# A change to a kernel

A Trainium2 kernel in Tile. Each change is traced through the code before it is run; then its result is given, and at the end why.

## The inputs

From the reference program:

~~~python
kernel_name = 'mk_conv_attn_hybrid_d2_conv_nchw128_14e81c'
~~~

The reference program's inputs, by name, type and shape:

~~~text
x: float32 [2, 128, 64, 64]
L0_conv_g1: float32 [128]
L0_conv_be1: float32 [128]
L0_conv_g2: float32 [128]
L0_conv_be2: float32 [128]
L0_conv_g3: float32 [128]
L0_conv_be3: float32 [128]
L0_conv_g4: float32 [128]
L0_conv_be4: float32 [128]
L0_conv_qkv_w: float32 [384, 128]
L0_conv_qkv_b: float32 [384]
L0_conv_rpb: float32 [4, 13, 13]
L0_conv_proj_w: float32 [128, 128]
L0_conv_proj_b: float32 [128]
L0_conv_w1: float32 [128, 128]
L0_conv_bl1: float32 [128]
L0_conv_w2: float32 [128, 128]
L0_conv_bl2: float32 [128]
L0_conv_w3: float32 [128, 128]
L0_conv_bl3: float32 [128]
L1_ffn_sigma: float32 [16]
L1_ffn_phi: float32 [4096, 16]
L1_ffn_M_u: float32 [4, 3, 128, 128]
L1_ffn_M_phi_plus: float32 [4, 16, 128, 128]
L1_ffn_M_phi_minus: float32 [4, 16, 128, 128]
L1_ffn_log_weights: float32 [4]
L1_ffn_gumbel: float32 [4]
~~~

## The kernel

This version passes the check below. Parts that the changes do not touch are left out, as marked.

~~~python
from contextlib import ExitStack
import concourse.bass as bass
import concourse.tile as tile
from concourse import mybir
from concourse.masks import make_identity
from concourse._compat import with_exitstack
F32 = mybir.dt.float32
AF = mybir.ActivationFunctionType
ALU = mybir.AluOpType
AX = mybir.AxisListType
PSUM = bass.MemoryType.PSUM
P = 128
NB = 2
T = 4096
TH = T // 2
NT = T // P
GW = 64
HEADS, DH, KW = 4, 32, 7
KF = 16
NBR = 4
MASKED = -1.0e30
DIAG = -1.0e6
QSCALE = DH ** -0.5
ASCALE = P ** -0.5
# ... lines 25 to 27 left out
RPW = 70
QT, WN, NTAB = 8, 14, 20
KEYS, HK = WN * WN, WN * WN // 2
TILES = (0, 7, 1, 2, 3, 4, 5, 6)
BAND = QT * GW
RPR = NTAB + 2
RLEN = (NTAB - 1) * RPW + NTAB
PLAN = {
# ... lines 36 to 52 left out
PERIOD = 2300
FIRST = (
# ... lines 55 to 57 left out
PHW = P + TH
CB, FB, SG = 256, 8, 4
SB = CB // SG
NC = CB + SB
CHUNKS = (0, 1, 4, 5, 2, 3, 6, 7)
BINS = NC // 2
GB = 4
BC = 64
LG = 2 * FB
GROW = 4 * LG * KF
# ... lines 68 to 84 left out
):
    nc = tc.nc
    const = ctx.enter_context(tc.tile_pool(name="const", bufs=1))
    xp = ctx.enter_context(tc.tile_pool(name="xp", bufs=1))
    lnp = ctx.enter_context(tc.tile_pool(name="lnp", bufs=3))
    dram = ctx.enter_context(tc.tile_pool(name="dram", bufs=1, space=bass.MemoryType.DRAM))
    first_ = ExitStack()
    fp = first_.enter_context(tc.tile_pool(name="first", bufs=1))
    ap_ = ExitStack()
    tp0 = ap_.enter_context(tc.tile_pool(name="l1_t0", bufs=1, side="right"))
    xa = [xp.tile([P, T], F32, tag=f"xa{b}", name=f"xa{b}") for b in range(NB)]
# ... lines 96 to 98 left out
    tt, tok, cm = [None, None], [None, None], [None, None]
    tt[0] = tp0.tile([P, NT, P], F32, name="tt0")
    tok[0] = fp.tile([P, NT, P], F32, name="tok0")
    cm[0] = fp.tile([P, T], F32, name="cm0")
# ... lines 103 to 108 left out
    ident = const.tile([P, P], F32, name="ident")
    make_identity(nc, ident)
    flip = const.tile([QT * QT, 2, QT * QT], F32, name="flip")
# ... lines 112 to 116 left out
    ndiag = const.tile([P, P], F32, name="ndiag")
    nc.vector.tensor_scalar(ndiag, ident, DIAG, None, ALU.mult)
    ones = const.tile([1, P], F32, name="ones")
    nc.vector.memset(ones, 1.0)
    mhalf = const.tile([P, KF], F32, name="mhalf")
    nc.vector.memset(mhalf, -0.5)
    seg = const.tile([P, NBR], F32, name="seg")
    def rsqrt(dst, var, eps):
        nc.vector.tensor_scalar(dst, var, eps, None, ALU.add)
        nc.gpsimd.tensor_tensor(dst, dst, mhalf[:, : dst.shape[1]], ALU.pow)
    def ln_statistics(src):
        n = src.shape[1]
        st = lnp.tile([P, 4, 6], F32, tag="ln_st", name="ln_st")
        mv = lnp.tile([P, 4, 2], F32, tag="ln_mv", name="ln_mv")
        rs = lnp.tile([P, 4], F32, tag="ln_rs", name="ln_rs")
        for j in range(n):
            nc.vector.bn_stats(st[:, j, :], src[:, j, :])
            nc.vector.bn_aggr(mv[:, j, :], st[:, j, :])
        rsqrt(rs[:, :n], mv[:, :n, 1], 1e-5)
        return mv, rs
    def ln_apply(dst, src, stats):
        mv, rs = stats
        for j in range(src.shape[1]):
            nc.vector.tensor_scalar(
                dst[:, j, :], src[:, j, :], mv[:, j, 0:1], rs[:, j : j + 1], ALU.subtract, ALU.mult
            )
    def layernorm(dst, src):
        ln_apply(dst, src, ln_statistics(src))
    def transposed(ps, src):
        for j in range(src.shape[1]):
            nc.tensor.transpose(ps[:, j * P : (j + 1) * P], src[:, j, :], ident)
    def token_tiles(b, n0, pt):
        for j in range(4):
            ph, f = divmod(n0 + j, FB)
            par, h = divmod(ph, 2)
            t0 = h * TH + 2 * f + par
            nc.tensor.transpose(
                pt[:, j * P : (j + 1) * P], xa[b][:, t0 : t0 + 2 * FB * (P - 1) + 1 : 2 * FB], ident
            )
# ... lines 156 to 170 left out
    with l0a:
        wp = l0.enter_context(tc.tile_pool(name="l0_w", bufs=1))
        bp = l0.enter_context(tc.tile_pool(name="l0_band", bufs=1))
        mp = l0.enter_context(tc.tile_pool(name="l0_m", bufs=3))
        ls = l0.enter_context(tc.tile_pool(name="l0_ln", bufs=6))
        big = l0a.enter_context(tc.tile_pool(name="l0_big", bufs=1))
        ap = l0a.enter_context(tc.tile_pool(name="l0_att", bufs=2))
        sp = l0a.enter_context(tc.tile_pool(name="l0_s", bufs=2))
        ps_m = l0a.enter_context(tc.tile_pool(name="l0_ps_m", bufs=5, space=PSUM))
        ps_t = l0a.enter_context(tc.tile_pool(name="l0_ps_t", bufs=2, space=PSUM))
        ps_o = l0a.enter_context(tc.tile_pool(name="l0_ps_o", bufs=1, space=PSUM))
        vdram = l0a.enter_context(tc.tile_pool(name="l0_dram", bufs=1, space=bass.MemoryType.DRAM))
        rings = [(ps_m, "bank"), (ps_t, "tokens")]
        w_sb = wp.tile([P, 896], F32, name="w_sb")
        v_sb = wp.tile([P, 11], F32, name="v_sb")
        r_sb = wp.tile([1, 4, P], F32, name="r_sb")
        tab = big.tile([P, 6, HEADS, KEYS], F32, name="tab")
        def l0_bank(kind=0):
            pool, tag = rings[kind]
            return pool.tile([P, 512], F32, tag=tag, name="bank")
        def flipped(h):
            pb = l0_bank()
            nc.tensor.matmul(
                pb[:, 0 : NTAB * NTAB], lhsT=flip.rearrange("p a q -> p (a q)"),
                rhs=rev[h].rearrange("p (n w) -> p n w", w=RPW)[:, :, 0:NTAB], start=True, stop=True,
            )
            nc.scalar.copy(base[:, h].rearrange("p n m -> p (n m)"), pb[:, 0 : NTAB * NTAB])
        def table(ci, h, eng):
            n0 = (6, 0, 3)[ci // 2]
            for hp, m0 in ((slice(0, 64), 6), (slice(64, P), 0)) if ci % 2 == 0 else ((slice(0, P), 3),):
                eng.tensor_tensor(
                    tab[hp, ci, h].rearrange("p (n m) -> p n m", m=WN),
                    mask[hp, ci].rearrange("p (n m) -> p n m", m=WN),
                    base[hp, h, n0 : n0 + WN, m0 : m0 + WN], ALU.subtract,
                )
# ... lines 206 to 208 left out
        gavg = wp.tile([P, 32, 4], F32, name="gavg")
# ... lines 210 to 220 left out
        rpb = vdram.tile([(6 + HEADS * RPR) * RPW], F32, name="rpb")
# ... lines 222 to 228 left out
        cb = wp.tile([P, 5], F32, name="cb")
        C_Q, C_K, C_V, C_1, C_3 = range(5)
        add = wp.tile([P, 2, P], F32, name="add")
        wide, centre = tt[0][:, 0:2, :], tt[0][:, 2, :]
        NG = GW // QT
        order = [(b, g) for b in range(NB) for g in range(NG)]
        vd = [vdram.tile([GW, GW, P], F32, name=f"vd{b}") for b in range(NB)]
        kT = big.tile([P, T], F32, name="kT")
        kv = kT.rearrange("p (r c) -> p r c", c=GW)
        norms, wins = {}, {}
        def ordered(image, tiles):
            nat = image.rearrange("p (r c q) -> p c r q", r=QT, q=QT)
            til = tiles.rearrange("p (c r q) -> p c r q", r=QT, q=QT)
            return (nat[:, 0:8:7], til[:, 0:2]), (nat[:, 1:7], til[:, 2:8])
        def rows_of(g):
            return slice(g * BAND, (g + 1) * BAND)
        def corner(g, c):
            return tuple(min(max(QT * i - 3, 0), GW - WN) for i in (g, c))
        def to_tokens(src, kind=1):
            pt = l0_bank(kind)
            for j in range(4):
                nc.tensor.transpose(pt[:, j * P : (j + 1) * P], src[:, j * P : (j + 1) * P], ident)
            return pt
        def linear(lo, zT):
            pl = l0_bank()
            nc.tensor.matmul(pl, lhsT=wg[:, lo : lo + P], rhs=zT, start=True, stop=True)
            return pl
        def group_norm(b):
            xb = xa[b]
            gst = mp.tile([P, 8, 6], F32, tag="gst", name="gst", bufs=1)
            gmv = mp.tile([P, 2], F32, tag="gmv", name="gmv", bufs=1)
# ... lines 260 to 265 left out
            gm = mp.tile([P, 1], F32, tag="gm", name="gm", bufs=2)
            gv = mp.tile([P, 1], F32, tag="gv", name="gv", bufs=1)
# ... lines 268 to 276 left out
            grs = mp.tile([P, 1], F32, tag="grs", name="grs", bufs=2)
# ... lines 278 to 281 left out
        def piece(name):
            def keep(f):
                pieces[name] = f
            return keep
        def statistics_pieces(stage, src):
            @piece(stage + "bn")
            def _(t, b, g):
                st = ls.tile([P, 4, 6], F32, tag="ln_st", name="ln_st")
                mv = t[stage + "mv"] = ls.tile([P, 4, 2], F32, tag="ln_mv", name="ln_mv")
                for j in range(4):
                    nc.vector.bn_stats(st[:, j, :], t[src][:, j * P : (j + 1) * P])
                for j in range(4):
                    nc.vector.bn_aggr(mv[:, j, :], st[:, j, :])
            @piece(stage + "pw")
            def _(t, b, g):
                rs = t[stage + "rs"] = ls.tile([P, 4], F32, tag="ln_rs", name="ln_rs")
                nc.gpsimd.tensor_scalar(rs, t[stage + "mv"][:, :, 1], 1e-5, None, ALU.add)
                nc.gpsimd.tensor_tensor(rs, rs, mhalf[:, 0:4], ALU.pow)
        def norm_pieces(stage, src):
            statistics_pieces(stage, src)
            @piece(stage + "nb")
            def _(t, b, g):
                nb = t[stage + "nb"] = ls.tile([P, 4], F32, tag="ln_nb", name="ln_nb")
                nc.vector.scalar_tensor_tensor(nb, t[stage + "mv"][:, :, 0], -1.0, t[stage + "rs"], ALU.mult, ALU.mult)
            def z_of(t):
                if stage + "z" not in t:
                    t[stage + "z"] = mp.tile([P, 4, P], F32, tag="z", name="z")
                return t[stage + "z"]
            @piece(stage + "za")
            def _(t, b, g):
                z, rs, nb = z_of(t), t[stage + "rs"], t[stage + "nb"]
                for j in range(2):
                    nc.scalar.activation(
                        z[:, j, :], t[src][:, j * P : (j + 1) * P], AF.Identity,
                        bias=nb[:, j : j + 1], scale=rs[:, j : j + 1],
                    )
            @piece(stage + "zd")
            def _(t, b, g):
                z, rs, mv = z_of(t), t[stage + "rs"], t[stage + "mv"]
                for j in range(2, 4):
                    nc.vector.tensor_scalar(
                        z[:, j, :], t[src][:, j * P : (j + 1) * P], mv[:, j, 0:1], rs[:, j : j + 1],
                        ALU.subtract, ALU.mult,
                    )
            @piece(stage + "tr")
            def _(t, b, g):
                t[stage + "pz"] = l0_bank()
                transposed(t[stage + "pz"], z_of(t))
            @piece(stage + "zT")
            def _(t, b, g):
                t[stage + "zT"] = mp.tile([P, 512], F32, tag="zT", name="zT")
                nc.scalar.copy(t[stage + "zT"], t[stage + "pz"])
        @piece("p.xg")
        def _(t, b, g):
            gm, grs = norms[b]
            eng = nc.vector if b == 0 and g < 3 else nc.gpsimd
            t["xg"] = bp.tile([P, BAND], F32, tag="xg", name="xg", bufs=5)
            for nat, til in ordered(xa[b][:, rows_of(g)], t["xg"]):
                eng.tensor_scalar(til, nat, gm, grs, ALU.subtract, ALU.mult)
        @piece("p.tok")
        def _(t, b, g):
            t["ptok"] = to_tokens(t["xg"])
        norm_pieces("p.", "ptok")
        @piece("p.q")
        def _(t, b, g):
            t["pq"] = linear(W_QKV, t["p.zT"])
        @piece("p.qT")
        def _(t, b, g):
            t["qT"] = ap.tile([P, BAND], F32, tag="qT", name="qT", bufs=3)
            nc.scalar.activation(t["qT"], t["pq"], AF.Identity, bias=cb[:, 0:1], scale=-QSCALE)
        @piece("p.k")
        def _(t, b, g):
            t["pk"] = linear(W_QKV + P, t["p.zT"])
        @piece("p.kT")
        def _(t, b, g):
            for nat, til in ordered(kT[:, rows_of(g)], t["pk"]):
                nc.vector.tensor_scalar(nat, til, cb[:, 1:2], None, ALU.add)
        @piece("p.v")
        def _(t, b, g):
            pv = t["pv"] = l0_bank()
            for j in range(4):
                nc.tensor.matmul(
                    pv[:, j * P : (j + 1) * P], lhsT=t["p.zT"][:, j * P : (j + 1) * P],
                    rhs=wg[:, W_QKV + 2 * P : W_PROJ], start=True, stop=True,
                )
        @piece("p.vc")
        def _(t, b, g):
            v = ap.tile([P, 4, P], F32, tag="v", name="v")
            nc.scalar.copy(v.rearrange("p j c -> p (j c)"), t["pv"])
            for i, c in enumerate(TILES):
                nc.sync.dma_start(
                    out=vd[b][g * QT : (g + 1) * QT, c * QT : (c + 1) * QT, :],
                    in_=v[(i % 2) * 64 : (i % 2 + 1) * 64, i // 2, :],
                )
            if g:
                windows(b, g - 1)
            if g == NG - 1:
                windows(b, g)
        def windows(b, g):
            for u in range(4):
                vw = ap.tile([HK, 2, 2, P], F32, tag="vw", name="vw", bufs=6)
                for ab in range(2):
                    r0, c0 = corner(g, TILES[2 * u + ab])
                    for ch in range(2):
                        r1 = r0 + ch * WN // 2
                        nc.sync.dma_start(out=vw[:, ch, ab, :], in_=vd[b][r1 : r1 + WN // 2, c0 : c0 + WN, :])
                wins[b, g, u] = vw
        def unit_pieces(u):
            name = f"u{u}."
            @piece(name + "S")
            def _(t, b, g):
                t[name + "S"] = [l0_bank() for _ in range(HEADS)]
                for h in range(HEADS):
                    hp = slice(h * DH, (h + 1) * DH)
                    for ab in range(2):
                        r0, c0 = corner(g, TILES[2 * u + ab])
                        nc.tensor.matmul(
                            t[name + "S"][h][ab * 64 : (ab + 1) * 64, 0:KEYS].rearrange("p (r c) -> p r c", c=WN),
                            lhsT=t["qT"][hp, (2 * u + ab) * 64 : (2 * u + ab + 1) * 64],
                            rhs=kv[hp, r0 : r0 + WN, c0 : c0 + WN], start=True, stop=True,
                        )
            def head_pieces(h):
                @piece(f"{name}t{h}")
                def _(t, b, g):
                    ci = {0: 0, NG - 1: 2}.get(g, 4) + (u > 0)
                    if name + "p" not in t:
                        t[name + "p"] = sp.tile([P, HEADS, KEYS], F32, tag="p", name="p")
                        t[name + "mn"] = ls.tile([P, HEADS], F32, tag="mn", name="mn")
                    nc.vector.tensor_tensor_reduce(
                        t[name + "p"][:, h, :], t[name + "S"][h][:, 0:KEYS], tab[:, ci, h, :], 1.0, 3.0e38,
                        ALU.add, ALU.min, t[name + "mn"][:, h : h + 1],
                    )
                @piece(f"{name}e{h}")
                def _(t, b, g):
                    if "den" not in t:
                        t["den"] = ls.tile([P, 4, HEADS], F32, tag="den", name="den")
                    p = t[name + "p"][:, h, :]
                    nc.scalar.activation(
                        p, p, AF.Exp, bias=t[name + "mn"][:, h : h + 1], scale=-1.0,
                        accum_out=t["den"][:, u, h : h + 1],
                    )
            for h in range(HEADS):
                head_pieces(h)
            def half_pieces(ch):
                @piece(f"{name}T{ch}")
                def _(t, b, g):
                    pt = t[f"{name}T{ch}"] = l0_bank()
                    for h in range(HEADS):
                        nc.tensor.transpose(
                            pt[0:HK, h * P : (h + 1) * P], t[name + "p"][:, h, ch * HK : (ch + 1) * HK], ident
                        )
                @piece(f"{name}c{ch}")
                def _(t, b, g):
                    pT = t[f"{name}c{ch}"] = sp.tile([HK, 512], F32, tag=f"pT{ch}", name="pT")
                    (nc.vector.tensor_copy if ch and u % 2 == 0 else nc.scalar.copy)(pT, t[f"{name}T{ch}"][0:HK])
# ... lines 437 to 439 left out
            def _(t, b, g):
                if "po" not in t:
                    t["po"] = ps_o.tile([P, 4, P], F32, tag="po", name="po")
# ... lines 443 to 455 left out
        def _(t, b, g):
            t["rden"] = ls.tile([P, 4 * HEADS], F32, tag="rden", name="rden")
            nc.vector.reciprocal(t["rden"], t["den"].rearrange("p u h -> p (u h)"))
        @piece("r.rb")
        def _(t, b, g):
            t["rb"] = ap.tile([P, 4 * HEADS, DH], F32, tag="rb", name="rb", bufs=1)
            nc.gpsimd.tensor_copy(t["rb"], t["rden"].unsqueeze(2).to_broadcast([P, 4 * HEADS, DH]))
        @piece("r.rdT")
        def _(t, b, g):
            t["pr"] = to_tokens(t["rb"].rearrange("p a d -> p (a d)"), 0)
        @piece("r.c")
        def _(t, b, g):
            t["rdT"] = ap.tile([P, BAND], F32, tag="rdT", name="rdT", bufs=1)
            nc.scalar.copy(t["rdT"], t["pr"])
        @piece("r.att")
        def _(t, b, g):
            t["att"] = bp.tile([P, BAND], F32, tag="att", name="att", bufs=1)
            nc.vector.tensor_tensor(t["att"], t["po"].rearrange("p u q -> p (u q)"), t["rdT"], ALU.mult)
        @piece("t.proj")
        def _(t, b, g):
            pt = t["pp"] = l0_bank(1)
            for j in range(4):
                nc.tensor.matmul(
                    pt[:, j * P : (j + 1) * P], lhsT=t["att"][:, j * P : (j + 1) * P],
                    rhs=wg[:, W_PROJ : W_PROJ + P], start=True, stop=True,
                )
        def added(i):
            return add[:, i : i + 1, :].to_broadcast([P, 4, P])
        @piece("t.pb")
        def _(t, b, g):
            t["x1"] = bp.tile([P, 512], F32, tag="x1", name="x1", bufs=2)
            nc.vector.tensor_tensor(
                t["x1"].rearrange("p (j c) -> p j c", c=P), t["pp"].rearrange("p (j c) -> p j c", c=P), added(0), ALU.add
            )
        norm_pieces("t1.", "x1")
        @piece("t.w1")
        def _(t, b, g):
            t["p1"] = linear(W_1, t["t1.zT"])
        @piece("t.x2")
        def _(t, b, g):
            t["x2"] = bp.tile([P, BAND], F32, tag="x2", name="x2", bufs=4)
            nc.vector.scalar_tensor_tensor(t["x2"], t["p1"], cb[:, C_1 : C_1 + 1], t["xg"], ALU.add, ALU.add)
        @piece("t.tx")
        def _(t, b, g):
            t["px"] = to_tokens(t["x2"])
        statistics_pieces("t2.", "px")
        @piece("t.add")
        def _(t, b, g):
            nc.gpsimd.tensor_scalar(t["x2"], t["x2"], cb[:, C_3 : C_3 + 1], None, ALU.add)
            for nat, til in ordered(xa[b][:, rows_of(g)], t["x2"]):
                nc.gpsimd.tensor_tensor(til, til, nat, ALU.add)
        @piece("t.w2")
        def _(t, b, g):
            t["p2"] = l0_bank()
            for j in range(4):
                nc.tensor.matmul(
                    t["p2"][:, j * P : (j + 1) * P], lhsT=t["x2"][:, j * P : (j + 1) * P], rhs=wg[:, W_2:W_3],
                    start=True, stop=True,
                )
        @piece("t.y")
        def _(t, b, g):
            t["y"] = bp.tile([P, 512], F32, tag="y", name="y", bufs=2)
            for j in range(4):
                js = slice(j * P, (j + 1) * P)
                nc.vector.scalar_tensor_tensor(
                    t["y"][:, js], t["p2"][:, js], t["t2.rs"][:, j : j + 1], add[:, 1, :], ALU.mult, ALU.add
                )
        @piece("t.yr")
        def _(t, b, g):
            nc.gpsimd.tensor_scalar(t["y"], t["y"], 0.0, None, ALU.max)
        norm_pieces("t3.", "y")
        @piece("t.w3")
        def _(t, b, g):
            t["p3"] = linear(W_3, t["t3.zT"])
        @piece("t.fin")
        def _(t, b, g):
            for (nat, til), (_, tx) in zip(ordered(xa[b][:, rows_of(g)], t["p3"]), ordered(xa[b][:, rows_of(g)], t["x2"])):
                nc.vector.tensor_tensor(nat, til, tx, ALU.add)
        halves = [n0 for h in range(2) for n0 in range(0, NT, 4) if n0 // FB % 2 == h]
        @piece("k.a")
        def _(t, b, g):
            t["n0"] = halves[g]
            t["ka"] = l0_bank()
            token_tiles(0, t["n0"], t["ka"])
        @piece("k.tt")
        def _(t, b, g):
            nc.scalar.copy(tt[0][:, t["n0"] : t["n0"] + 4, :].rearrange("p j c -> p (j c)"), t["ka"])
        @piece("k.bn")
        def _(t, b, g):
            st = ls.tile([P, 4, 6], F32, tag="ln_st", name="ln_st")
            mv = t["kmv"] = ls.tile([P, 4, 2], F32, tag="kmv", name="kmv", bufs=2)
            for j in range(4):
                nc.vector.bn_stats(st[:, j, :], tt[0][:, t["n0"] + j, :])
            for j in range(4):
                nc.vector.bn_aggr(mv[:, j, :], st[:, j, :])
        @piece("k.pw")
        def _(t, b, g):
            rs = t["krs"] = ls.tile([P, 4], F32, tag="krs", name="krs", bufs=2)
            nc.gpsimd.tensor_scalar(rs, t["kmv"][:, :, 1], 1e-5, None, ALU.add)
            nc.gpsimd.tensor_tensor(rs, rs, mhalf[:, 0:4], ALU.pow)
        @piece("k.z")
        def _(t, b, g):
            for j in range(4):
                nc.gpsimd.tensor_scalar(
                    tok[0][:, t["n0"] + j, :], tt[0][:, t["n0"] + j, :], t["kmv"][:, j, 0:1], t["krs"][:, j : j + 1],
                    ALU.subtract, ALU.mult,
                )
        @piece("k.b")
        def _(t, b, g):
            t["kb"] = l0_bank()
            transposed(t["kb"], tok[0][:, t["n0"] : t["n0"] + 4, :])
        @piece("k.cm")
        def _(t, b, g):
            nc.scalar.copy(cm[0][:, t["n0"] * P : (t["n0"] + 4) * P], t["kb"])
        def products_(pb, i, lo, be, row):
            nc.tensor.matmul(
                pb[:, i : i + 1], lhsT=w_sb[:, lo : lo + P], rhs=v_sb[:, be : be + 1], start=True, stop=row is None
            )
            if row is not None:
                nc.tensor.matmul(pb[:, i : i + 1], lhsT=r_sb[:, row, :], rhs=ones[:, 0:1], start=False, stop=True)
        def gains(lo, hi, g):
            nc.vector.tensor_scalar(wg[:, lo:hi], w_sb[:, lo:hi], v_sb[:, g : g + 1], None, ALU.mult)
        made = {}
        def weights():
            pb = made["w"] = l0_bank()
            for i, lo, be, row in (
                (C_Q, W_QKV, V_BE1, None), (C_K, W_QKV + P, V_BE1, None), (C_V, W_QKV + 2 * P, V_BE1, R_VB),
            ):
                products_(pb, i, lo, be, row)
        def weights_kept():
            pb = made["w"]
            nc.vector.tensor_tensor(cb[:, C_Q : C_K + 1], pb[:, C_Q : C_K + 1], v_sb[:, V_QB : V_KB + 1], ALU.add)
            nc.vector.tensor_copy(cb[:, C_V : C_V + 1], pb[:, C_V : C_V + 1])
            gains(W_QKV, W_PROJ, V_G1)
            nc.vector.tensor_scalar(cb[:, 0:1], cb[:, 0:1], -QSCALE, None, ALU.mult)
# ... lines 591 to 622 left out
        def second():
            for c in range(4):
                nc.gpsimd.dma_start(out=xa[1][:, c * 1024 : (c + 1) * 1024], in_=xin[1, :, c * 1024 : (c + 1) * 1024])
# ... lines 626 to 644 left out
        held = (
            ("r.att", "t.proj", 1), ("t.pb", "t1.za", 2), ("t.pb", "t1.zd", 2), ("t.x2", "t.fin", 4),
            ("t.y", "t3.za", 2), ("t.y", "t3.zd", 2),
        )
        mine = [[e[2] for e in events if e[1] == k and e[2][:1] in ("r", "t") and e[2] != "t.add"] for k in bands]
        def rest(k, n):
            while n and n < len(mine[k]) and mine[k][n - 1] not in free:
                n += 1
            return n
# ... lines 654 to 665 left out
        for at, k, name, f in events:
# ... lines 667 to 674 left out
        engines = mybir.EngineType
        with tc.manual_schedule(engines={engines.PE, engines.DVE, engines.Activation, engines.Pool}):
            for f in now:
                f()
    t_in, t_filter, t_out = _transforms()
    us = dram.tile([BINS, 2, SG, FB, NB, 2, P], F32, name="us")
    gs = dram.tile([BINS, 2, SG, GROW], F32, name="gs")
    with ap_:
        tp = ap_.enter_context(tc.tile_pool(name="l1_t", bufs=1, side="right"))
        ep = ap_.enter_context(tc.tile_pool(name="l1_e", bufs=8, side="right"))
        sp = ap_.enter_context(tc.tile_pool(name="l1_s", bufs=2, side="right"))
        ps_o = ap_.enter_context(tc.tile_pool(name="l1_ps_o", bufs=1, space=PSUM))
        ps_m = ap_.enter_context(tc.tile_pool(name="l1_ps_m", bufs=6, space=PSUM))
        def bank():
            return ps_m.tile([P, 512], F32, tag="bank", name="bank")
        mu = tp.tile([P, 3, P], F32, name="mu")
        tr = tp.tile([P, 2, NC], F32, name="tr")
        nc.sync.dma_start(out=tr, in_=nc.inline_tensor(t_in, "t_in").ap().rearrange("(h p) c -> p h c", p=P))
        sg = tp.tile([P, KF], F32, name="sg")
        wt = tp.tile([P, NBR], F32, name="wt")
        one = tp.tile([P, 512], F32, name="one")
        nc.gpsimd.memset(one, 1.0)
        zc = tp.tile([P, 2, TH + 1], F32, name="zc")
        nc.gpsimd.memset(zc[:, :, 0:1], 0.0)
        def attention(b, fill):
            part = sp.tile([P, NT, 8], F32, tag="part", name="part", bufs=1)
            pairs = [(a, c) for a in range(8) for c in range(a, 8)]
            chunk = lambda a: slice(CHUNKS[a] * 512, (CHUNKS[a] + 1) * 512)
            def weights(a, c, k):
                n = 4 * CHUNKS[a] + k
                ps = bank()
                nc.tensor.matmul(
                    ps, lhsT=cm[b][:, n * P : (n + 1) * P], rhs=cm[b][:, chunk(c)], start=True, stop=True
                )
                if a == c:
                    ks = slice(k * P, (k + 1) * P)
                    nc.vector.tensor_tensor(ps[:, ks], ps[:, ks], ndiag, ALU.add)
                e = ep.tile([P, 512], F32, tag="e", name="e")
                nc.scalar.activation(e, ps, AF.Exp, bias=0.0, scale=ASCALE, accum_out=part[:, n, c : c + 1])
                return e
            def turned(a, c, m, es):
                pt = bank()
                for k in range(4):
                    nc.tensor.transpose(pt[:, k * P : (k + 1) * P], es[k][:, m * P : (m + 1) * P], ident)
                et = ep.tile([P, 512], F32, tag="et", name="et", bufs=4)
                n = 4 * CHUNKS[c] + m
                nc.vector.tensor_tensor_reduce(
                    et, pt, one, 1.0, 0.0, ALU.mult, ALU.add, part[:, n, a : a + 1]
                )
                return et
            own = None
            def onto(a, n, e, first, last):
                nonlocal own
                if first:
                    own = ps_o.tile([P, 512], F32, tag="own", name="own")
                nc.tensor.matmul(own, lhsT=tok[b][:, n, :], rhs=e, start=first, stop=last)
                if last:
                    xs = xa[b][:, chunk(a)]
                    if a:
                        nc.vector.tensor_tensor(xs, own, xs, ALU.add)
                    else:
                        nc.vector.tensor_copy(xs, own)
                    fill(CHUNKS[a], part)
            late = []
            es = [weights(0, 0, k) for k in range(4)]
            for i, (a, c) in enumerate(pairs):
                following = pairs[i + 1] if i + 1 < len(pairs) else None
                coming = []
                if a != c:
                    other = ps_o.tile([P, 512], F32, tag="other", name="other")
                for k in range(0, 4, 2):
                    for j in (k, k + 1):
                        if following:
                            coming.append(weights(*following, j))
                        if a == c:
                            while late:
                                onto(*late.pop(0))
                            onto(a, 4 * CHUNKS[a] + j, es[j], j == 0, a == 7 and j == 3)
                        else:
                            nc.tensor.matmul(
                                other, lhsT=tok[b][:, 4 * CHUNKS[a] + j, :], rhs=es[j], start=(j == 0), stop=(j == 3)
                            )
                        if late:
                            onto(*late.pop(0))
                        fill()
                    if a != c:
                        for j in (k, k + 1):
                            late.append((a, 4 * CHUNKS[c] + j, turned(a, c, j, es), False, c == 7 and j == 3))
                if a != c:
                    xs = xa[b][:, chunk(c)]
                    if a:
                        nc.vector.tensor_tensor(xs, other, xs, ALU.add)
                    else:
                        nc.vector.tensor_copy(xs, other)
                es = coming
        def after(b, c, part):
            n0 = 4 * c
            ph, f0 = divmod(n0, FB)
            par, h = divmod(ph, 2)
            pt = bank()
            for j in range(4):
                nc.tensor.transpose(pt[:, j * P : (j + 1) * P], xa[b][:, (n0 + j) * P : (n0 + j + 1) * P], ident)
            rden = sp.tile([P, 4], F32, tag="rden", name="rden")
            nc.vector.tensor_reduce(rden, part[:, n0 : n0 + 4, :], AX.X, ALU.add)
            nc.vector.reciprocal(rden, rden)
            for j in range(4):
                nc.vector.scalar_tensor_tensor(
                    tt[b][:, n0 + j, :], pt[:, j * P : (j + 1) * P], rden[:, j : j + 1], tt[b][:, n0 + j, :],
                    ALU.mult, ALU.add,
                )
            yield
            z = sp.tile([P, 4, P], F32, tag="z4", name="z4")
            layernorm(z, tt[b][:, n0 : n0 + 4, :])
            yield
            yield True
            pt = bank()
            transposed(pt, z)
            s0 = 1 + h * (TH // 2)
# ... lines 793 to 798 left out
            def store(m0, q, src):
                nc.sync.dma_start(
                    out=us[m0 // 2 : (m0 + P) // 2, :, 2 * h + q, f0 : f0 + 4, b, par, :].rearrange(
                        "g r f d -> (g r) f d"
                    ),
                    in_=src.rearrange("p (f d) -> p f d", d=P),
                )
            for m0 in (0, P):
                for q in range(2):
                    rows_ = slice(q * SB, (q + 1) * SB)
                    pu = bank()
                    nc.tensor.matmul(pu, lhsT=tr[rows_, h, m0 : m0 + P], rhs=z2[rows_], start=True, stop=True)
                    ub = sp.tile([P, 512], F32, tag="ub", name="ub", bufs=3)
                    (nc.scalar.copy if q else nc.vector.tensor_copy)(ub, pu)
                    store(m0, q, ub)
                yield
            banks = [bank() for q in range(2)]
            for i in range(2):
                for q in range(2):
                    rows_ = slice(q * SB, (q + 1) * SB)
                    nc.tensor.matmul(
                        banks[q][i * 64 : (i + 1) * 64, 0:256], lhsT=tr[rows_, h, 2 * P : NC],
                        rhs=z2[rows_, i * 256 : (i + 1) * 256], start=True, stop=True,
                    )
            ub = sp.tile([P, 512], F32, tag="ub", name="ub", bufs=3)
            for q in range(2):
                (nc.scalar.copy if q else nc.vector.tensor_copy)(ub[:, q * 256 : (q + 1) * 256], banks[q][:, 0:256])
                for i in range(2):
                    nc.sync.dma_start(
                        out=us[P:, :, 2 * h + q, f0 + 2 * i : f0 + 2 * i + 2, b, par, :].rearrange("g r f d -> (g r) f d"),
                        in_=ub[i * 64 : (i + 1) * 64, q * 256 : (q + 1) * 256].rearrange("p (f d) -> p f d", d=P),
                    )
            yield
        def short_lags(b, h):
            for par in range(2):
                n0 = (par * 2 + h) * FB
                for f0 in range(0, FB, 4):
                    pt = bank()
                    transposed(pt, tt[b][:, n0 + f0 : n0 + f0 + 4, :])
                    nc.scalar.copy(xa[b][:, (n0 + f0) * P : (n0 + f0 + 4) * P], pt)
                    yield
                xv = xa[b][:, n0 * P : (n0 + FB) * P].rearrange("p (f c) -> p f c", f=FB)
                for c0 in range(0, P, 64):
                    py = bank()
                    for lag in range(3):
                        from_par = (par - lag) % 2
                        back = (lag - par + from_par) // 2
                        s0 = 1 + (h * P + c0) * FB - back
                        nc.tensor.matmul(
                            py, lhsT=mu[:, lag, :], rhs=zc[:, from_par, s0 : s0 + 512], start=(lag == 0), stop=(lag == 2)
                        )
                    pv = py.rearrange("p (c f) -> p f c", f=FB)
                    first = h == 0 and c0 == 0
                    for lo, hi, s in ((0, 32, 0), (32, 64, 1)) if first else ((0, 64, 2 + h),):
                        xs = xv[:, :, c0 + lo : c0 + hi]
                        nc.vector.scalar_tensor_tensor(
                            xs, pv[:, :, lo:hi], seg[:, s : s + 1], xs, ALU.mult, ALU.add
                        )
                    yield
        def branch_weights():
            lw = sp.tile([P, NBR], F32, tag="lw", name="lw")
            gu = sp.tile([P, NBR], F32, tag="gu", name="gu")
            nc.sync.dma_start(out=lw, in_=log_w.partition_broadcast(P))
            nc.sync.dma_start(out=gu, in_=gumbel.partition_broadcast(P))
            nc.sync.dma_start(out=sg, in_=sigma.partition_broadcast(P))
            yield
            quarter = sp.tile([P, KF], F32, tag="quarter", name="quarter")
            nc.gpsimd.memset(quarter, 0.25)
            nc.gpsimd.tensor_tensor(sg, sg, quarter, ALU.pow)
            z = sp.tile([P, NBR], F32, tag="z", name="z")
            nc.vector.tensor_tensor(z, lw, gu, ALU.add)
            m = sp.tile([P, 1], F32, tag="zm", name="zm")
            nc.vector.tensor_reduce(m, z, AX.X, ALU.max)
            nc.vector.tensor_scalar(z, z, m, None, ALU.subtract)
            ys = sp.tile([P, NBR], F32, tag="ys", name="ys")
            tot = sp.tile([P, 1], F32, tag="tot", name="tot")
            nc.scalar.activation(ys, z, AF.Exp, bias=0.0, scale=1.0, accum_out=tot)
            nc.vector.reciprocal(tot, tot)
            nc.vector.tensor_scalar(ys, ys, tot, None, ALU.mult)
            yield
            nc.vector.tensor_reduce(m, ys, AX.X, ALU.max)
            oh = sp.tile([P, NBR], F32, tag="oh", name="oh")
            nc.vector.tensor_scalar(oh, ys, m, None, ALU.is_equal)
            seen = sp.tile([P, NBR], F32, tag="seen", name="seen")
# ... lines 883 to 888 left out
            for j in range(NBR):
                nc.vector.tensor_copy(seg[:, j : j + 1], seen[:, NBR - 1 - j : NBR - j])
            nc.vector.tensor_tensor(wt, oh, ys, ALU.subtract)
            nc.vector.tensor_tensor(wt, wt, ys, ALU.add)
# ... lines 893 to 895 left out
        def mixed(dst, src):
            dst2 = dst.rearrange("p k e -> p (k e)")
            for i in range(NBR):
                st = sp.tile([P, 4, P], F32, tag="st", name="st")
                n = src.shape[1]
                nc.sync.dma_start(out=st[:, 0:n], in_=src[i].rearrange("k d e -> d k e"))
                st2 = st[:, 0:n].rearrange("p k e -> p (k e)")
                if i == 0:
                    nc.vector.tensor_scalar(dst2, st2, wt[:, 0:1], None, ALU.mult)
                else:
                    nc.vector.scalar_tensor_tensor(dst2, st2, wt[:, i : i + 1], dst2, ALU.mult, ALU.add)
        def filter_matrices(mpl, mmi):
            for k0 in range(0, KF, 4):
                for dst, src in ((mpl, m_plus), (mmi, m_minus)):
                    mixed(dst[:, k0 : k0 + 4, :], src[:, k0 : k0 + 4])
                    yield
                a, d = (m[:, k0 : k0 + 4, :].rearrange("p k e -> p (k e)") for m in (mpl, mmi))
                s = sp.tile([P, 512], F32, tag="st", name="mdiff")
                nc.vector.tensor_tensor(s, a, d, ALU.subtract)
                nc.vector.tensor_tensor(a, a, d, ALU.add)
                for k in range(4):
                    ks = slice(k * P, (k + 1) * P)
                    nc.vector.tensor_scalar(a[:, ks], a[:, ks], sg[:, k0 + k : k0 + k + 1], None, ALU.mult)
                    nc.vector.tensor_scalar(d[:, ks], s[:, ks], sg[:, k0 + k : k0 + k + 1], None, ALU.mult)
                yield
        def filters():
            fr = sp.tile([P, 2, 4 * BINS], F32, tag="fr", name="fr", bufs=1)
            nc.sync.dma_start(out=fr, in_=nc.inline_tensor(t_filter, "t_filter").ap().rearrange("(a p) c -> p a c", p=P))
            def lags(c0):
                pn = sp.tile([P, KF, 2, LG], F32, tag="st", name="pn")
                nc.sync.dma_start(
                    out=pn.rearrange("p k l f -> p (k l) f"),
                    in_=bass.AP(phi_pad.tensor, P - FB + c0 * FB, [[FB, P], [PHW, 2 * KF], [1, LG]]),
                )
                ph = sp.tile([P, 2, LG, KF], F32, tag="ph", name="ph", bufs=2)
                for l in range(2):
                    nc.vector.tensor_copy(ph[:, l], pn[:, :, l, ::-1].rearrange("p k f -> p f k"))
                return ph
            ph = []
            for c0 in (0, P):
                ph.append(lags(c0))
                yield
            banks, sums = {}, {}
            def more(m, j):
                banks[m] = bank()
                rows_ = slice(j % 2 * SB, (j % 2 + 1) * SB)
                nc.tensor.matmul(
                    banks[m], lhsT=fr[rows_, j // 2, m * P : (m + 1) * P],
                    rhs=ph[j // 2][rows_].rearrange("p l f k -> p (l f k)"), start=True, stop=True,
                )
            def keep(m, j):
                if j == 0:
                    sums[m] = sp.tile([P, 512], F32, tag="sum", name="sum", bufs=2)
                    nc.scalar.copy(sums[m], banks[m])
                else:
                    nc.vector.tensor_tensor(sums[m], banks[m], sums[m], ALU.add)
                nb = P // 4
                nc.sync.dma_start(
                    out=gs[m * nb : (m + 1) * nb, :, SG - 1 - j].rearrange("g r (o c) -> (g r) o c", o=2), in_=sums[m]
                )
            begin = [4 * (m // 2) + m % 2 for m in range(4 * BINS // P)]
            for slot in range(begin[-1] + SG):
                mine = [(m, slot - s0) for m, s0 in enumerate(begin) if 0 <= slot - s0 < SG]
                for mj in mine:
                    more(*mj)
                for mj in mine:
                    keep(*mj)
                yield
        def filler(b, steps, kept=None):
            urgent, done = [], []
            def fill(c=None, part=None):
                if c is not None:
                    done.append(c)
                    urgent.append(after(b, c, part))
                    if len(done) % 4 == 0:
                        held = kept if kept is not None and len(done) == 4 else urgent
                        held.append(short_lags(b, len(done) // 4 - 1))
                    return
                for queue in (urgent, steps):
                    while queue:
                        got = next(queue[0], False)
                        if got is None:
                            return
                        if got:
                            break
                        queue.pop(0)
            return fill, urgent
        def drain():
            rings[:] = [(ps_m, "bank")] * 2
            for i, f in enumerate(later):
                f()
                if i % 3 == 2:
                    yield
            l0.close()
            tp1 = ap_.enter_context(tc.tile_pool(name="l1_t1", bufs=1, side="right"))
            tt[1] = tp1.tile([P, NT, P], F32, name="tt1")
            tok[1] = tp1.tile([P, NT, P], F32, name="tok1")
            cm[1] = tp1.tile([P, T], F32, name="cm1")
            yield
        chosen = branch_weights()
        next(chosen)
        steps = [drain(), chosen, filters(), tokens(1, bank)]
        fill, left = filler(0, steps)
        attention(0, fill)
        for gen in steps:
            for _ in gen:
                pass
        first_.close()
        l1 = ctx.enter_context(tc.tile_pool(name="l1", bufs=1))
        mpl = l1.tile([P, KF, P], F32, name="mpl")
        mmi = l1.tile([P, KF, P], F32, name="mmi")
        inv = l1.tile([P, 3, CB], F32, name="inv")
        ctp = ctx.enter_context(tc.tile_pool(name="blocks", bufs=5))
        def blocks(q):
            ct = ctp.tile([P, 2, 320], F32, tag="ct", name="ct")
            for o in range(2):
                for l in range(2):
                    src = bass.AP(
                        gs.tensor, gs.offset + 4 * q * SG * GROW + (2 * o + l) * LG * KF,
                        [[GROW, 4 * SG], [KF, FB], [1, (FB + l) * KF]],
                    )
                    nc.sync.dma_start(out=ct[:, o, l * 144 : l * 144 + (FB + l) * KF], in_=src)
            return ct
        first_blocks = []
        def load_blocks():
            for q in range(4):
                first_blocks.append(blocks(q))
                yield
        steps = [*left, filter_matrices(mpl, mmi), load_blocks()]
        kept = []
        fill, left = filler(1, steps, kept)
        attention(1, fill)
        for gen in steps:
            for _ in gen:
                pass
        kept = kept.pop()
        for gen in left:
            for _ in gen:
                next(kept, None)
        for _ in kept:
            pass
    tb_ = nc.inline_tensor(t_out, "t_out").ap().rearrange("(a p) c -> p a c", p=P)
    nc.sync.dma_start(out=inv, in_=tb_)
    for s, (lo, hi) in enumerate(((0, 32), (32, 64), (64, 128), (128, 256))):
        nc.vector.tensor_scalar(inv[:, :, lo:hi], inv[:, :, lo:hi], seg[:, s : s + 1], None, ALU.mult)
    outf = out.rearrange("b c h w -> b c (h w)")
    with ExitStack() as cv:
        cp = cv.enter_context(tc.tile_pool(name="conv", bufs=5))
        obp = cv.enter_context(tc.tile_pool(name="ob", bufs=1))
        ps_c = cv.enter_context(tc.tile_pool(name="ps_c", bufs=6, space=PSUM))
        ps_p = cv.enter_context(tc.tile_pool(name="ps_p", bufs=2, space=PSUM))
        ob = obp.tile([P, 2, NB, FB, 2 * BC, 2], F32, name="ob")
        ob_last = obp.tile([P, 2, NB, FB, BINS - 2 * BC, 2], F32, name="ob_last")
        def inputs(q):
            ut = cp.tile([P, NB, 2, P], F32, tag="ut", name="ut")
            nc.sync.dma_start(
                out=ut.rearrange("p b s d -> p (b s d)"),
                in_=us[2 * q : 2 * q + 2].rearrange("g i r f b s d -> (g i r f) (b s d)"),
            )
            return ut
        def group():
            y = cp.tile([P, 8, KF, 2, 32], F32, tag="y", name="y", bufs=2)
            for q in range(GB // 2):
                ct, ut = ahead.pop(0)
                for par in range(2):
                    cv_ = ct[:, :, 0 : 288 + par * 32].rearrange("p o (l c) -> p o l c", l=2)[:, :, :, 0 : FB * KF]
                    for b in range(NB):
                        for f in range(2):
                            fp = slice(f * 64, (f + 1) * 64)
                            pc = ps_c.tile([P, 2, 2, FB * KF], F32, tag="pc", name="pc")
                            nc.tensor.matmul(pc, lhsT=ut[fp, b, par, :], rhs=cv_[fp], start=True, stop=True)
                            (nc.scalar.copy if f else nc.vector.tensor_copy)(
                                y[:, 4 * f : 4 * f + 4, :, par, b * 2 * FB + q : (b + 1) * 2 * FB : 2],
                                pc.rearrange("p r l (t k) -> p (r l) k t", k=KF),
                            )
                if to_load:
                    q_ = to_load.pop(0)
                    ahead.append((blocks(q_), inputs(q_)))
            return y
        def project(g, y, acc, l, k):
            nc.tensor.matmul(
                acc, lhsT=(mmi if l else mpl)[:, k, :], rhs=y[:, 1::2, k, ::-1, :] if l else y[:, 0::2, k, :, :],
                start=(l == 0 and k == 0), stop=(l == 1 and k == KF - 1),
            )
            if l == 1 and k == KF - 1:
                o_, g0 = (ob, g * GB) if g * GB < 2 * BC else (ob_last, g * GB - 2 * BC)
                ov = o_.rearrange("p s b t g r -> p (s b t) (g r)")[:, :, g0 * 2 : (g0 + GB) * 2]
                nc.scalar.copy(
                    ov.rearrange("p m (q x) -> p x m q", q=2), acc.rearrange("p (x m q) -> p x m q", x=4, q=2)
                )
        def back_into(chunk, b, par, f0):
            pt = ps_c.tile([P, 2, P], F32, tag="pc", name="pt")
# ... lines 1088 to 1090 left out
            t = cp.tile([P, 4, P], F32, tag="t", name="t", bufs=4)
            nc.scalar.copy(t[:, 0:2, :], pt)
            yield True
            py = ps_c.tile([P, 2, CB], F32, tag="pc", name="py")
            for j in range(2):
                nc.tensor.matmul(py[:, j, :], lhsT=t[:, j, :], rhs=inv[:, chunk, :], start=True, stop=True)
            xv = xa[b][:, par * TH : (par + 1) * TH].rearrange("p (h f c) -> p f h c", h=2, f=FB)[:, f0 : f0 + 2]
            nc.vector.tensor_tensor(xv, py.rearrange("p f (h c) -> p f h c", h=2), xv, ALU.add)
            yield None
        places = [(b, par, f0) for b in range(NB) for par in range(2) for f0 in range(0, FB, 2)]
        to_load = list(range(BINS // 2))
        ahead = [(ct, inputs(to_load.pop(0))) for ct in first_blocks]
        rest = []
        with tc.manual_schedule(engines={mybir.EngineType.PE}):
            y = group()
            for g in range(BINS // GB):
                following = group() if g + 1 < BINS // GB else None
                acc = ps_p.tile([P, 64 * GB], F32, tag="acc", name="acc")
                for l in range(2):
                    for k in range(KF):
                        project(g, y, acc, l, k)
                        if rest and k in ((3, 11) if g >= 2 * BC // GB else (7,)):
                            if next(rest[0], None) is None:
                                rest.pop(0)
                y = following
                if (g + 1) * GB in (BC, 2 * BC):
                    rest += [back_into(g * GB // BC, *p) for p in places]
            for steps in rest:
                for _ in steps:
                    pass
        turned_ = {}
        for b in range(NB):
            for par in range(2):
                pt = ps_c.tile([P, 4, P], F32, tag="pc", name="pt")
# ... lines 1125 to 1127 left out
                turned_[b, par] = cp.tile([P, 4, P], F32, tag="t", name="t", bufs=4)
                nc.scalar.copy(turned_[b, par], pt)
        for h in range(2):
            for b in range(NB):
                o = cp.tile([P, P, FB, 2], F32, tag="o", name="o", bufs=2)
                for par in range(2):
                    xv = xa[b][:, par * TH + h * (TH // 2) : par * TH + (h + 1) * (TH // 2)]
                    xv = xv.rearrange("p (f c) -> p f c", f=FB)
                    odd, even = (ps_c.tile([P, 4, P], F32, tag="pc", name="py") for _ in range(2))
# ... lines 1137 to 1151 left out
    def seen(offset):
        q, k = np.arange(QT)[:, None], np.arange(WN)[None, :]
        lo = np.clip(offset + q - 3, 0, WN - KW)
        return (k >= lo) & (k < lo + KW)
# ... lines 1156 to 1166 left out
    def parts(n):
        n = np.arange(n)[:, None]
        a = 2 * np.pi * ((f * n) % NC) / NC
        return np.cos(a), -np.sin(a), (1.0 - 2.0 * (n % 2)) + 0.0 * f
    def pack(*cols):
        return np.stack(cols, axis=-1).reshape(cols[0].shape[0], -1).astype(np.float32)
    c, m, alt = parts(CB)
    seg = pack(c, np.where(real, alt, m))
# ... lines 1175 to 1179 left out
_OUT = (2, 128, 64, 64)
def kernel(**inputs):
# ... lines 1182 to 1186 left out
    l1 = {k[len("L1_ffn_"):]: v for k, v in a.items() if k.startswith("L1_ffn_")}
# ... lines 1188 to 1215 left out
    for name, v in laid.items():
        v = np.ascontiguousarray(v)
        arrays[f"in_{name}_dram"] = v
        args.append(nc.dram_tensor(f"in_{name}_dram", v.shape, mybir.dt.from_np(v.dtype), kind="ExternalInput").ap())
    args.append(nc.dram_tensor("out_0_dram", _OUT, F32, kind="ExternalOutput").ap())
# ... lines 1221 to 1225 left out
~~~

## The check

Each version is built for the chip and then run in the instruction-level simulator with its race detector on. The run must end, and the outputs must be finite and agree with the reference within bounds. A version can fail by a data race, a semaphore race, a deadlock, NaN or inf, wrong values, a read of memory that it has not written, or a refusal by the build. The simulator fills memory that was never written with NaN and refuses most reads of bytes that still belong to an earlier tile. Tile gives a tile its slot at its first write; tiles of one tag take their slots in the order in which the code first writes them, while other ready work may be reordered; a deadlock over slots is found when the kernel is built. The race detector takes semaphore waits and drains, with what follows from them, as order. Queue order serves between TensorE's matmuls and transposes, except in the row-tile case below; on another engine it does not order a compute instruction's write after an earlier compute instruction's read, whatever the distance. It also counts as data races, when nothing orders them, two engines on one PSUM bank and 32-partition quadrant, reads included; two matmuls from different row tiles of one tiling mode into one bank and quadrant; and two Pool instructions in which different Q7 cores both read or both write the same 16 partitions, the cores being counted from each operand's start partition. A wait on an engine's compute instruction covers its earlier compute instructions. Most reads of SBUF or PSUM bytes last written under another tensor's name are refused, padding included.

## Change 1, to the kernel above

~~~diff
--- before.py
+++ after.py
@@ -1021,10 +1021,19 @@
             for q in range(4):
                 first_blocks.append(blocks(q))
                 yield
-        steps = [*left, filter_matrices(mpl, mmi), load_blocks()]
+        def idle(n):
+            for _ in range(n):
+                yield True
+        def way_back():
+            nc.sync.dma_start(out=inv, in_=nc.inline_tensor(t_out, "t_out").ap().rearrange("(a p) c -> p a c", p=P))
+            for s, (lo, hi) in enumerate(((0, 32), (32, 64), (64, 128), (128, 256))):
+                nc.vector.tensor_scalar(inv[:, :, lo:hi], inv[:, :, lo:hi], seg[:, s : s + 1], None, ALU.mult)
+            yield
+        steps = [*left, idle(12), filter_matrices(mpl, mmi), way_back(), load_blocks()]
         kept = []
         fill, left = filler(1, steps, kept)
-        attention(1, fill)
+        with tc.manual_schedule(engines={engines.DVE}):
+            attention(1, fill)
         for gen in steps:
             for _ in gen:
                 pass
@@ -1034,10 +1043,6 @@
                 next(kept, None)
         for _ in kept:
             pass
-    tb_ = nc.inline_tensor(t_out, "t_out").ap().rearrange("(a p) c -> p a c", p=P)
-    nc.sync.dma_start(out=inv, in_=tb_)
-    for s, (lo, hi) in enumerate(((0, 32), (32, 64), (64, 128), (128, 256))):
-        nc.vector.tensor_scalar(inv[:, :, lo:hi], inv[:, :, lo:hi], seg[:, s : s + 1], None, ALU.mult)
     outf = out.rearrange("b c h w -> b c (h w)")
     with ExitStack() as cv:
         cp = cv.enter_context(tc.tile_pool(name="conv", bufs=5))
~~~

### Trace

1. The diff, hunk by hunk.
- Hunk 1a adds the generator `idle(n)`, which yields True n times and emits no instruction.
- Hunk 1b adds `way_back()`: one SP DMA into `inv` (pool `l1`, [128, 3, 256] fp32) and four VectorE `tensor_scalar` on column ranges of `inv` with `seg[:, s : s + 1]`.
- Hunk 1c changes `steps` to `[*left, idle(12), filter_matrices(mpl, mmi), way_back(), load_blocks()]`.
- Hunk 1d wraps `attention(1, fill)` in `tc.manual_schedule(engines={engines.DVE})`. This covers, among others, the tags `bank`, `own`, `other`, `e`, `et`, `part`, `st`, `ub`, `z4`, `rden` and `ct`.
- Hunk 2 removes the same DMA and four scalings from after the `ap_` block.

2. Names. `engines = mybir.EngineType` is assigned inside `with l0a:` at function level, so it is still bound here. `inv`, `seg` and `t_out` are all defined before `way_back` runs. `seg` is [P, NBR] = [128, 4], and s runs 0..3. The ranges (0,32), (32,64), (64,128), (128,256) cover CB = 256. All operands are SBUF fp32 starting at partition 0, which is legal for VectorE.

3. How does `fill()` treat `idle`? For `steps`, `got = next(queue[0], False)` is True, so `if got: break` leaves the `while`, the `for` ends, and nothing is emitted or popped. Calls 1 to 12 that reach `idle` do nothing. Call 13 gets False, pops it, and goes straight on to `filter_matrices`. In `urgent`, a None returns before `steps` is reached, so those calls do not consume `idle`.

4. Counting calls. `pairs` has 36 entries, and each runs `fill()` 4 times (j = 0..3), giving 144 calls. `fill(CHUNKS[a], part)` fires when `last` is true, that is `c == 7 and j == 3`, flushed from `late` in the next pair.
- The first one comes after pairs (0,0)..(0,7), about 32 calls in.
- `left` from batch 0 holds at least `after(0, 7)` (about 7 yields) and `short_lags(0, 1)` (2 × (2 + 2) = 8 yields), plus any unfinished earlier ones.
- `filter_matrices` has 4 × 3 = 12 yields, `way_back` 1 and `load_blocks` 4.
- The total is about 15 + 12 + 12 + 1 + 4 = 44 or more, competing with `urgent` later on.
- Whatever remains runs in `for gen in steps: for _ in gen: pass`, which ignores the yielded value.

So `way_back` runs exactly once, inside or just after the attention.

5. Is `seg` written before `way_back` reads it? The write is `nc.vector.tensor_copy(seg[:, j : j + 1], seen[...])` in `branch_weights`. That generator, `chosen`, sits in the first `steps` list and is exhausted at the latest by the loop before `first_.close()`. It is therefore traced before `attention(1, ...)` begins, and Tile tracks the read-after-write on the `const` tile. `short_lags(0, ...)` already reads `seg` at the same stage. Lines 883-888 and 893-895 are left out. No printed line rewrites `seg` later.

6. Is `inv` scaled once and before its readers? The removed block is the only other writer. The readers are `rhs=inv[:, chunk, :]` in `back_into` and possibly lines 1137-1151, which are left out; all are traced after `ap_` closes. The waits that went with the old block were DMA → scaling, `seg` → scaling and scaling → matmul. The new block generates the same three. The four scalings are in place on disjoint columns, so they do not overlap one another.

7. Can `inv` have its slot this early? `l1` is entered after `first_.close()` and reuses that space. The first write of `inv` must follow the release of `tok[0]` and `cm[0]`, whose printed readers are the matmuls of `attention(0)`, all traced earlier. `mpl` and `mmi` from the same pool are first written by `filter_matrices` one step ahead. Pool sizes do not change: `inv` was already declared in `l1` at this point, so no space sum is needed.

8. Does the moved trace position of `filter_matrices` tangle slots? Tag `st` in `sp` has bufs=2.
- Trip k0 = 0, `mixed(mpl...)`: four `st` tiles are each filled by DMA and read by one VectorE op. Tile i+2 needs only the reader of tile i.
- `mdiff` is written and last read inside one yield segment.
- The last trip, k0 = 12, is the same.

No `st` tile lives across a yield, and none of these steps holds a PSUM `bank`. A delay of 12 calls therefore changes no slot lifetime.

9. Does delaying `steps` alter `urgent` and `kept`? `urgent` is served first on each call, regardless of the state of `steps`. The items of `left` stay at the front, in the same positions. The `after` and `short_lags` pieces keep their places relative to the attention code.

10. Can a fixed VectorE order deadlock? The printed pages do not spell out `manual_schedule`. The kernel uses it twice, with lists of pieces in traced order, which reads as "keep trace order on these engines". Under that reading a cycle needs a VectorE instruction waiting on a slot whose release depends on a later VectorE instruction. Tiles first written by VectorE, among others:
- `et` (bufs=4): written at k = 0 for j = 0,1 and consumed by `onto` during k = 2. Written again for j = 2,3 and consumed in the next pair. At most two are pending when a new pair is written, and the consumer matmuls come earlier in the trace.
- `ub` (bufs=3): released by its store DMA.
- `rden`: used within one segment.
- `z4` (bufs=2): spans `yield` and `yield True`, but `urgent` runs one `after` at a time.
- `ln_*` (bufs=3): local to `layernorm`.

None of these waits on a later VectorE instruction.

11. Tiles written by other engines. Tag `bank` has 6 slots. In the printed code of this region each bank's readers are traced in the same segment as its writer. `banks` in `after` holds two at once. Whether the `pt` after `yield True` crosses a yield lies in lines 793-798, which are left out.
- `other` (1 slot) is released by the add at the end of its pair, before the next `other`.
- `own` is released at `last`, and `while late` flushes before `first` allocates the next one.
- `e` (8 slots): in pair (a, c), four `es` are live and `coming` adds four, reaching 8. The ninth is written in the next pair, after the old four have had their last read.
- `part` (bufs=1): batch 1's first write needs `after(0, 7, part)` to read the old tile. That read is in `left`, after `weights(0, 0, k)` in trace order. Step 12 follows this.

12. The `part` question. `es = [weights(0, 0, k) ...]` emits a VectorE add `ps[:, ks] + ndiag`, then a ScalarE activation with `accum_out=part`. That activation must wait for the release of batch 0's `part`, whose last reader is `nc.vector.tensor_reduce(rden, part...)` in `after(0, 7)`.

The last `fill(CHUNKS[7], part)` fires inside `onto` at j = 3 of pair (7,7), and the plain `fill()` follows it. `urgent` then holds `after(0,6)`, queued at j = 0 of (7,7), ahead of it. `after(0,6)` took calls j = 0, 1, 2. At j = 2 its `yield True` breaks to `steps`, and j = 3 continues it. So `after(0,7)` is unstarted and its `tensor_reduce` is traced inside `attention(1)`. Earlier `after` generators of about 7 calls each may back up further.

13. VectorE order from there. The four diagonal adds of `weights(0,0,k)` hold 4 banks, and their activations block on `part`.
- Pair (0,0), j = 0: `weights(0,1,0)` takes bank 5, and its activation is also blocked. `fill()` continues an older `after` and needs a bank: number 6.
- j = 1: `weights(0,1,1)` needs a seventh bank. With banks first written in code order, later banks wait on the blocked ones, and only one slot cycles until `weights(0,1,1)` takes it.
- All six slots are then blocked on `part`. The leftover `after(0,6)` pieces need further banks, and their VectorE copies (`tensor_copy(ub, pu)`) are traced before the `tensor_reduce` of `after(0,7)`.

With free order, that `tensor_reduce` needs no bank and can run early. `part`'s release follows, which is how the passing version proceeds. With trace order fixed, the reduce queues behind copies that wait for banks, those banks wait for activations, and the activations wait for `part`. This is a cycle.

14. Weighing. Names, `seg`, `inv` and `idle` close cleanly. The single-slot `part` tile, released by a read traced after the new tile's writers, combines with fixed VectorE order and six banks to form a slot cycle. The forecast is a deadlock found at build. The doubt is the exact reach of `manual_schedule`.

Verdict before the run: it deadlocks (chance of passing: 17 in 100).

### Result

The version deadlocked.

~~~text
DeadlockException: Deadlock detected!
Tile st_10151 (needed by I-10152, InstDMACopy from kernel.py::901) is waiting for a slot of tag 'st' (without tag= or offset=, a tile's tag is its name) of pool 'l1_s' (bufs=2); all of that tag's slots are held by st_10145, st_10148.
Tile part_9599 (needed by I-9604, InstActivation from kernel.py::713) is waiting for a slot of tag 'part' (without tag= or offset=, a tile's tag is its name) of pool 'l1_s' (bufs=1); all of that tag's slots are held by part_6726.
Tile bank_9641 (needed by I-9642, InstMatmult from kernel.py::810) is waiting for a slot of tag 'bank' (without tag= or offset=, a tile's tag is its name) of pool 'l1_ps_m' (bufs=6); all of that tag's slots are held by bank_9600, bank_9605, bank_9610, bank_9615, bank_9620, bank_9636.
Tile ct_12361 (needed by I-12362, InstDMACopy from kernel.py::1017) is waiting for a slot of tag 'ct' (without tag= or offset=, a tile's tag is its name) of pool 'blocks' (bufs=5); all of that tag's slots are held by ct_10578, ct_10603, ct_10614, ct_10641, ct_12330.
If the tiles on a line above must be live at the same time, raise bufs= for their tag or give some of them another tag.
  line 1226, in kernel: with tile.TileContext(nc) as tc:
~~~

## Trying a fix

Steps 12 and 13 found it: `part_9599` waits for `part_6726`, and `bank_9641` for six held banks, the leftover store matmul standing before the old `part`'s reduce in VectorE order. Batch 1's `part` needs another slot; batch 0's finished `fr` supplies one without more space.

~~~diff
--- before.py
+++ after.py
@@ -698,5 +698,5 @@
         nc.gpsimd.memset(zc[:, :, 0:1], 0.0)
         def attention(b, fill):
-            part = sp.tile([P, NT, 8], F32, tag="part", name="part", bufs=1)
+            part = sp.tile([P, NT, 8], F32, tag="fr" if b else "part", name="part", bufs=1)
             pairs = [(a, c) for a in range(8) for c in range(a, 8)]
             chunk = lambda a: slice(CHUNKS[a] * 512, (CHUNKS[a] + 1) * 512)
~~~

Batch 1's activations then wait only for the matmuls that read `fr`, all traced before `attention(1, fill)`, so the leftover reduce of the old `part` may come later. The tag keeps its size: `fr` takes 5120 bytes per partition, `part` 1024. In the printed code the other tags used in `attention(1, fill)` release each slot earlier in trace than its next use. The left-out lines 793 to 798 and the reach of `manual_schedule` remain the risk. Chance of passing: 85 in 100.

The patched version passed the check.

The run bears out the slot cycle; nothing ran on a chip. The patch cures the fault and keeps the whole change; it gives up only batch 1's independence from the `fr` slot. In VectorE order stands not the "store matmul" but its reader `tensor_copy(ub, pu)`. "wait only for the matmuls that read `fr`" holds for the `part` slot alone: each activation also waits for its own bank's matmul and, on the diagonal, its add.

## Why change 1 failed

The message gives the rule: when all slots of its tag are held, a tile waits until a holder is released. With trace order fixed on VectorE, a reduce that needs no bank still queues behind a copy that needs one. Before the change the same `part` and `left` were safe because free order let that reduce go early.

The Trainium skill's "PSUM — Partial Sum Buffer" page calls the VectorE queue strict FIFO.

On a chip. The build stops while the instructions are being ordered, so no program exists and nothing reaches a chip.

The trace in hindsight. Steps 12 and 13 decided it.

One count in step 13 is probably false: "`weights(0,1,1)` needs a seventh bank". The store segment of `after` that is likely traced at j = 0 allocates two banks (q = 0, 1), which would make it the eighth tile: 5 + 2 + 1. The numbers between `bank_9620` and `bank_9636` fit this, but lines 793 to 798 are left out. Either way it takes the sixth slot.

Step 10 guessed that `manual_schedule` keeps trace order; the deadlock, and the pass of the patched version with the schedule left in place, agree with that, so this reach is inferred from the runs. Step 10 also found no wait on a later VectorE instruction because it listed only tiles that VectorE writes first; `bank` and `part` close the cycle through other engines.

Step 4's "about 7 yields" rested on left-out lines, since the printed ones give six: five statements, one of them in a loop of two. Step 12's further backlog was a guess and is not needed. Two smaller slips decided nothing. In step 4, the `last` of a = 7 is reached directly in pair (7,7), not flushed from `late` in a next pair. In step 7, `tok[0]` has another printed reader, the transposes of `k.b`, which are also traced earlier.

To carry over. When a change fixes an engine's order over a region, list each tile, whatever its `bufs`, that needs a slot whose release waits for an access on that engine traced after the tile's first write. Then count the slots, of any tag, held by work blocked on that tile. Check whether any instruction ahead of the releasing access on that engine needs one more, itself or through what it waits for.
